# A change to a kernel

A Trainium2 kernel in raw Bass. Each change is traced through the code before it is run; then its result is given, and at the end why.

## The inputs

From the reference program:

~~~python
kernel_name = 'mk_sandwich_d1_jaxref_r8_36f747'
~~~

The reference program's inputs, by name, type and shape:

~~~text
L0_attn_x: float32 [16, 256, 128]
L0_attn_Wqkv: float32 [384, 128]
L0_attn_bqkv: float32 [384]
L0_attn_Wout: float32 [128, 128]
L0_attn_bout: float32 [128]
L0_attn_Wimp: float32 [1, 128]
L0_attn_bimp: float32 [1]
L0_attn_Walpha: float32 [16, 128]
L0_attn_balpha: float32 [16]
L0_attn_spike_threshold: float32 []
L0_attn_log_k: float32 [16]
L0_attn_qk_scale: float32 []
L0_ffn_Wr: float32 [8, 128]
L0_ffn_W1: float32 [8, 128, 512]
L0_ffn_b1: float32 [8, 512]
L0_ffn_Wo: float32 [512, 128]
L0_ffn_bo: float32 [128]
L0_ffn_gamma: float32 [128]
L0_ffn_beta: float32 [128]
~~~

## The kernel

This version passes the check below. Parts that the changes do not touch are left out, as marked.

~~~python
from contextlib import ExitStack
from math import factorial
import concourse.bass as bass
from concourse import mybir
ALU = mybir.AluOpType
ACT = mybir.ActivationFunctionType
F32 = mybir.dt.float32
F16 = mybir.dt.float16
BF16 = mybir.dt.bfloat16
AX = mybir.AxisListType.X
ds = bass.ds
P = 128
LN_EPS = 1e-5
FFN_EPS = 1e-12
M_MIN = 1.00000095367431640625
HS = 16.0
MASKED = -1e30
def sandwich(nc, x, w_all, b_all, wout, bout, thr, log_k, qk_scale, wr, w1, b1, wo, bo, gamma, beta, out):
    N, C = x.shape
    H = log_k.shape[1]
    D = C // H
    NE, _, FI = w1.shape
    NP_ = w_all.shape[1]
    NT = N // P
    TB = 2
    NB = NT // TB
    FC = FI // P
    QI, KI, VI, II, AI = 0, C, 2 * C, 3 * C, 3 * C + 1
    G4 = 4
    NG = NT // G4
    CH = 1024
    CHUNKS = [(0, (0, 1), (0, 1, 2, 3)), (0, (2, 3), (0, 1, 2, 3)), (1, (0, 1), (0, 1)),
              (1, (2, 3), (0, 1)), (1, (0, 1), (2, 3)), (1, (2, 3), (2, 3))]
    NC_ = len(CHUNKS)
    HALVES = 2 * NC_
    YW = H // 2 * (D + 1)
    def heads_of(c):
        tt, rows, quads = CHUNKS[c]
        width = P * (tt + 1)
        got = []
        for bank, r in enumerate(rows):
            for n, g in enumerate(quads):
                got.append((4 * g + r, bank * 512 + n * width, width))
        return got
    ctx = ExitStack()
    with ctx:
        def sb(name, shape, dt=F32):
            return ctx.enter_context(nc.sbuf_tensor(name, shape, dt))
        def ps(name, shape, dt=F32):
            return ctx.enter_context(nc.psum_tensor(name, shape, dt))
        def sem(name):
            return ctx.enter_context(nc.semaphore(name))
        xin = sb("xin", [P, NT, C])
        yatt = xin
        big = sb("big", [P, NT * NP_])
# ... lines 56 to 73 left out
        ident = sb("ident", [P, P])
# ... lines 75 to 79 left out
        st6 = sb("st6", [P, NT, 6])
        mu = sb("mu", [P, NT])
        var = sb("var", [P, NT])
        tmp = sb("tmp", [P, 2, NT])
        nmr = sb("nmr", [P, NT])
        zaf = za[:, :, :, :].rearrange("p a c n -> p (a c n)")
        zbf = zb[:, :, :].rearrange("p c n -> p (c n)")
# ... lines 87 to 101 left out
        w1s = big[:, 0:NE * FI].rearrange("p (e f) -> p e f", e=NE)
# ... lines 103 to 106 left out
        o += C
        wrs = big[:, o:o + NE]
        o += NE
        b1s = big[0:NE, o:o + FI]
        o += FI
        bouts, bos, gams, bets = (big[:, o + n * C:o + (n + 1) * C] for n in range(4))
        o += 4 * C
        xte = big[:, o:o + 2 * G4 * P].rearrange("p (u n) -> p u n", u=2)
        o += 2 * G4 * P
        gel = big[:, o:o + FC * G4 * P].rearrange("p (k n) -> p k n", k=FC)
        o += FC * G4 * P
        oht = big[0:NE, o:o + 2 * G4 * P].rearrange("e (u n) -> e u n", u=2)
        o += 2 * G4 * P
        assert o <= NT * NP_
        GC = G4 * C
        x1 = zaf[:, 0:NT * C].rearrange("p (t n) -> p t n", n=C)
        br = zaf[:, NT * C:2 * NT * C].rearrange("p (t n) -> p t n", n=C)
# ... lines 124 to 127 left out
        hts = ytr
        lg = zbf[:, 4 * GC:4 * GC + G4 * NE].rearrange("p (t e) -> p t e", e=NE)
        lgm = zbf[:, 4 * GC + 64:4 * GC + 64 + G4]
        eqr = zbf[:, 4 * GC + 128:4 * GC + 128 + G4 * NE].rearrange("p (t e) -> p t e", e=NE)
        eqm = zbf[:, 4 * GC + 192:4 * GC + 192 + G4]
        oh = zbf[:, 5 * GC:5 * GC + 2 * G4 * NE].rearrange("p (u t e) -> p u t e", u=2, t=G4)
        ohb = zbf[:, 5 * GC + 64:5 * GC + 64 + G4 * NE].bitcast(BF16).rearrange("p (u t e) -> p u t e", u=2, t=G4)
        rank = zbf[:, 4 * GC + 256:4 * GC + 256 + NE]
        score = [ps(f"score{n}", [P, CH]) for n in range(2)]
        tra = [ps(f"tra{n}", [P, 512]) for n in range(2)]
        bld = ps("bld", [P, 8 * P], F16)
        yps = ps("yps", [P, 512])
        bldf = bld[:, :].bitcast(F32)
# ... lines 141 to 179 left out
        wc_in = sem("wc_in")
# ... lines 181 to 191 left out
        oh_ok = sem("oh_ok")
        oh_tr = sem("oh_tr")
        oht_ok = sem("oht_ok")
        mk_ps = sem("mk_ps")
        xe_ok = sem("xe_ok")
        xe_used = sem("xe_used")
        pre_ps = sem("pre_ps")
        gel_ok = sem("gel_ok")
        dn_ps = sem("dn_ps")
        yf_ok = sem("yf_ok")
        fin_ok = sem("fin_ok")
        out_ok = sem("out_ok")
        c_cp = sem("c_cp")
        hs_ok = sem("hs_ok")
        hln_ok = sem("hln_ok")
        tm_ps = sem("tm_ps")
        stat_c = sem("stat_c")
        root_c = sem("root_c")
        rstd_c = sem("rstd_c")
        nrm_ok = sem("nrm_ok")
        bn_ok = sem("bn_ok")
        dve_b = sem("dve_b")
        x1_ok = sem("x1_ok")
        oh_step = sem("oh_step")
        yr_ok = sem("yr_ok")
        gb_ok = sem("gb_ok")
        block = ctx.enter_context(nc.Block())
        seen = sem("seen")
        CONSTS = 10
        EUC, HYP = 0, 1
        @block.sync
        def _(sp):
            xv = x.rearrange("(t p) n -> p t n", p=P)
            sp.dma_start(xin[:, :, :], xv).then_inc(x_in, 16)
            sp.dma_start(wall[:, :], w_all).then_inc(wa_in, 16)
            sp.dma_start(ball[:, :], b_all.broadcast_to([P, NP_])).then_inc(wa_in, 16)
            sp.dma_start(lk[:, :], log_k.broadcast_to([P, H])).then_inc(cn_in, 16)
            sp.dma_start(sc1[:, 0:1], thr.broadcast_to([P, 1])).then_inc(cn_in, 16)
            sp.dma_start(sc1[:, 1:2], qk_scale.broadcast_to([P, 1])).then_inc(cn_in, 16)
            sp.wait_ge(v_ok, 2 * NB)
            sp.dma_start(wouts, wout).then_inc(wc_in, 16)
            sp.dma_start(bouts, bout.broadcast_to([P, C])).then_inc(wc_in, 16)
            sp.dma_start(wrs, wr).then_inc(wc_in, 16)
            sp.dma_start(w1s, w1.rearrange("e p f -> p e f")).then_inc(wc_in, 16)
            sp.dma_start(wos, wo.rearrange("(k p) n -> p k n", p=P)).then_inc(wc_in, 16)
            sp.dma_start(b1s, b1).then_inc(wc_in, 16)
            sp.dma_start(bos, bo.broadcast_to([P, C])).then_inc(wc_in, 16)
            sp.dma_start(gams, gamma.broadcast_to([P, C])).then_inc(wc_in, 16)
            sp.dma_start(bets, beta.broadcast_to([P, C])).then_inc(wc_in, 16)
            sp.wait_ge(t_ps, NB * HALVES)
            sp.dma_start(x1, xv).then_inc(xc_in, 16)
            ov = out.rearrange("(t p) n -> p t n", p=P)
            with sp.Fori(0, NG) as n:
                sp.wait_ge(fin_ok, n + 1)
                sp.dma_start(ov[:, ds(n * G4, G4), :], x1[:, ds(n * G4, G4), :]).then_inc(out_ok, 16)
            sp.wait_ge(out_ok, 16 * NG)
        def reuse(eng, signal, count):
            if not (isinstance(count, int) and count <= 0):
                eng.wait_ge(signal, count)
        def groups(eng, group):
            group(0, 0)
            group(1, 1)
            with eng.Fori(1, NG // 2) as i:
                group(i * 2, 0)
                group(i * 2 + 1, 1)
        def expert_groups(eng, group):
            group(0, 0)
            group(1, 1)
            with eng.Fori(1, NG // 2 - 1) as i:
                group(i * 2, 0)
                group(i * 2 + 1, 1)
            group(NG - 2, 0)
            group(NG - 1, 1, last=True)
        def items(prev, work):
            if prev and work:
                return [("floor", 0), ("floor", 1), ("mix", 0), ("floor", 2), ("floor", 3), ("mix", 1), ("floor", 4),
                        ("floor", 5), ("mix", 2), ("mix", 3), ("mix", 4), ("mix", 5)]
            return [("floor" if work else "mix", c) for c in range(NC_)]
        def steps(eng, step):
            step(0, 0, has_prev=False, has_two=False)
            step(1, 1, has_two=False)
            step(2, 0)
            with eng.Fori(0, (NB - 4) // 2) as i:
                step(i * 2 + 3, 1)
                step(i * 2 + 4, 0)
            step(NB - 1, 1, build=False)
            step(NB, 0, work=False, build=False)
        @block.gpsimd
        def _(pool):
# ... lines 281 to 295 left out
            TS = 13
# ... lines 297 to 301 left out
                def per_head(a):
                    return a.unsqueeze(3).broadcast_to([P, TB, H, D])
# ... lines 304 to 337 left out
            def factors(b, par, first):
                if not first:
                    pool.wait_ge(x_ok, (b - 1) * NC_)
                nc.gpsimd.tensor_copy(acb[:, par, :].rearrange("p (t h) -> p t h", h=H),
                                      acf[:, ds(b * TB, TB), :]).then_inc(v_ok, 1)
            def values(b, par, first):
                if not first:
                    pool.wait_ge(pv_ok, (b - 1) * HALVES)
                for t in range(TB):
                    last = nc.gpsimd.tensor_copy(
                        vone[:, par, t, :, 0:D],
                        proj[:, ds(b * TB + t, 1), VI:VI + C].rearrange("p a (h d) -> p (a h) d", d=D))
                last.then_inc(v_ok, 1)
            def subtract(b, par, c):
                tt = CHUNKS[c][0]
                pool.wait_ge(sc_ok, b * NC_ + c + 1)
                pool.sem_inc(seen)
                for h, col, width in heads_of(c):
                    v = za[:, par, c, col:col + width]
                    last = nc.gpsimd.tensor_scalar(v, v, -1.0, mxs[:, par, tt * H + h:tt * H + h + 1],
                                                   ALU.mult, ALU.add)
                last.then_inc(sub_ok, 1)
            def step(s, par, has_prev=True, has_two=True, work=True, build=True):
                if work:
                    factors(s, par, not has_prev)
                if build:
                    tokens(s + 1)
                for c in range(NC_):
                    if has_prev:
                        subtract(s - 1, 1 - par, c)
                    if work and c == 3:
                        values(s, par, not has_prev)
            tokens(0)
            steps(pool, step)
            def group1(n, u):
                pool.wait_ge(y_ok, NB)
                reuse(pool, c_tr, n)
                nc.gpsimd.tensor_copy(ycp[:, u, :].rearrange("p (t n) -> p t n", n=C),
                                      yatt[:, ds(n * G4, G4), :]).then_inc(c_cp, 1)
            groups(pool, group1)
            def group2(n, u):
                pool.wait_ge(hs_ok, n + 1)
                nc.gpsimd.tensor_copy(hln[:, ds(n * G4, G4), :],
                                      hs[:, u, :].rearrange("p (t n) -> p t n", n=C)).then_inc(hln_ok, 1)
            groups(pool, group2)
        @block.tensor
        def _(pe):
            pe.wait_ge(const_ok, CONSTS)
            pe.wait_ge(wa_in, 32)
            def group3(n, u):
                pe.wait_ge(xn_ok, n + 1)
                reuse(pe, xnt_ok, n)
                for k in range(G4):
                    last = nc.tensor.transpose(tra[u][:, k * P:(k + 1) * P], xn[:, u, k, :], ident[:, :])
                last.then_inc(xnt_ps, 1)
                pe.wait_ge(xnt_ok, n + 1)
                for k in range(G4):
                    reuse(pe, proj_ok, n * G4)
                    nc.tensor.matmul(score[k // 2][:, (k % 2) * 512:(k % 2) * 512 + NP_],
                                     xnt[:, u, k * P:(k + 1) * P], wall[:, :],
                                     start=True, stop=True).then_inc(proj_ps, 1)
            groups(pe, group3)
            def fill(b, kind, side, idx):
                pe.wait_ge(tok_ok, b + 1)
                pe.wait_ge(opd_ok, idx)
                for g in range(4):
                    for t in range(TB):
                        src = stk[:, t, 2 * side + kind, 4 * g:4 * g + 4, :, :].rearrange("p h s d -> p (h s d)")
                        last = nc.tensor.transpose(bld[:, (g * TB + t) * P:(g * TB + t + 1) * P], src, ident16[:, :])
                last.then_inc(fill_ok, 1)
# ... lines 408 to 444 left out
            def turn(b, par, c):
                pe.wait_ge(sub_ok, b * NC_ + c + 1)
                for j in range(2):
                    k = 2 * c + j
                    reuse(pe, exp_ok, b * HALVES + k - 1)
                    for n in range(4):
                        last = nc.tensor.transpose(tra[j][:, n * P:(n + 1) * P],
                                                   za[:, par, c, j * 512 + n * P:j * 512 + (n + 1) * P], ident[:, :])
                    last.then_inc(t_ps, 1)
# ... lines 454 to 474 left out
            def untangle(b, idx):
                pe.wait_ge(yev_ok, b + 1)
                pe.wait_ge(opd_ok, idx)
                for tt in range(TB):
                    for half in range(2):
                        last = nc.tensor.transpose(bldf[:, (tt * 2 + half) * YW:(tt * 2 + half + 1) * YW],
                                                   ysb[:, (half * TB + tt) * P:(half * TB + tt + 1) * P],
                                                   ident[0:YW, 0:YW])
                last.then_inc(ytr_ps, 1)
# ... lines 484 to 486 left out
                def prod(pos):
                    produce(s, par, work, has_prev, pos)
# ... lines 489 to 558 left out
            pe.wait_ge(y_ok, NB - 1)
            untangle(NB - 1, 4 * NB)
            pe.wait_ge(sc_ok, NB * NC_)
            pe.wait_ge(wc_in, 16 * 9)
            def group4(n, u):
                pe.wait_ge(c_cp, n + 1)
                reuse(pe, c_ev, n)
                for k in range(G4):
                    last = nc.tensor.transpose(tra[u][:, k * P:(k + 1) * P], ycp[:, u, k * P:(k + 1) * P], ident[:, :])
                last.then_inc(c_tr, 1)
                pe.wait_ge(c_ev, n + 1)
                reuse(pe, ao_ok, n)
                for k in range(G4):
                    last = nc.tensor.matmul(score[u][:, k * P:(k + 1) * P], ytr[:, u, k * P:(k + 1) * P], wouts,
                                            start=True, stop=True)
                last.then_inc(c_pj, 1)
            groups(pe, group4)
            pre_bank = [score[0][:, 0:512], score[0][:, 512:1024], score[1][:, 0:512], score[1][:, 512:1024]]
            def route(n, u):
                pe.wait_ge(hs_ok, n + 1)
                reuse(pe, oht_ok, n)
                for k in range(G4):
                    last = nc.tensor.transpose(bldf[:, k * P:(k + 1) * P], hs[:, u, k * P:(k + 1) * P], ident[:, :])
                last.then_inc(h_tr, 1)
                pe.wait_ge(h_ev, n + 1)
                for k in range(G4):
                    last = nc.tensor.matmul(bldf[:, k * NE:(k + 1) * NE], hts[:, u, k * P:(k + 1) * P], wrs,
                                            start=True, stop=True)
                last.then_inc(lg_ps, 1)
                pe.wait_ge(oh_ok, n + 1)
                for k in range(G4):
                    last = nc.tensor.transpose(bldf[0:NE, k * P:(k + 1) * P], oh[:, u, k, :], ident[:, :])
                last.then_inc(oh_tr, 1)
            def spread(n, u, e):
                if e < 2:
                    reuse(pe, xe_ok, n * NE)
                else:
                    pe.wait_ge(xe_ok, n * NE + e - 1)
                for k in range(G4):
                    last = nc.tensor.matmul(tra[e % 2][:, k * P:(k + 1) * P],
                                            ohb[:, u, k, e:e + 1].broadcast_to([P, P]), identb[:, :],
                                            start=True, stop=True)
                last.then_inc(mk_ps, 1)
            def up(n, u):
                pe.wait_ge(oht_ok, n + 1)
                spread(n, u, 0)
                spread(n, u, 1)
                for f in range(FC):
                    reuse(pe, gel_ok, n * FC)
                    nc.tensor.matmul(pre_bank[f], b1s[:, f * P:(f + 1) * P], oht[:, u, :], start=True, stop=False)
                for e in range(NE):
                    pe.wait_ge(xe_ok, n * NE + e + 1)
                    for f in range(FC):
                        last = nc.tensor.matmul(pre_bank[f], w1s[:, e, f * P:(f + 1) * P], xte[:, e % 2, :],
                                                start=False, stop=(e == NE - 1))
                        if e == NE - 1:
                            last.then_inc(pre_ps, 1)
                    if e < NE - 1:
# ... lines 617 to 619 left out
            def down(n):
                pe.wait_ge(gel_ok, (n + 1) * FC)
                reuse(pe, yf_ok, n)
                for k in range(G4):
                    for f in range(FC):
                        last = nc.tensor.matmul(yps[:, k * P:(k + 1) * P], gel[:, f, k * P:(k + 1) * P], wos[:, f, :],
                                                start=(f == 0), stop=(f == FC - 1))
                last.then_inc(dn_ps, 1)
            def expert_group(n, u, last=False):
                up(n, u)
                if not last:
                    route(n + 1, 1 - u)
                down(n)
            route(0, 0)
            expert_groups(pe, expert_group)
        @block.scalar
        def _(act):
            act.wait_ge(dve_a, 1)
            nc.scalar.activation(curv[:, 1, :], curv[:, 0, :], ACT.Exp).then_inc(act_a, 1)
            nc.scalar.activation(sc1[:, 2:3], sc1[:, 1:2], ACT.Exp, scale=-1.0).then_inc(act_a, 1)
            act.wait_ge(act_a, 1)
            nc.scalar.activation(curv[:, 2, :], curv[:, 1, :], ACT.Ln, bias=1.0).then_inc(act_a, 1)
            act.wait_ge(stat_ok, 1)
            nc.scalar.activation(nmr[:, :], var[:, :], ACT.Sqrt).then_inc(root_ok, 1)
            def group5(n, u):
                act.wait_ge(rstd_ok, 1)
                reuse(act, xnt_ps, n)
                for k in range(G4):
                    last = nc.scalar.activation(
                        xn[:, u, k, :], xin[:, ds(n * G4 + k, 1), :].rearrange("p a n -> p (a n)"), ACT.Identity,
                        scale=var[:, ds(n * G4 + k, 1)], bias=nmr[:, ds(n * G4 + k, 1)])
                last.then_inc(xn_ok, 1)
# ... lines 652 to 662 left out
            def evac(par, kind, side, idx):
                act.wait_ge(fill_ok, idx + 1)
                nc.scalar.activation(opd[:, par, 2 * side + kind, :, :].rearrange("p g n -> p (g n)"), bld[:, :],
                                     ACT.Copy).then_inc(opd_ok, 1)
            def log(s, par, c):
                act.wait_ge(z_ok, s * NC_ + c + 1)
                nc.scalar.activation(za[:, par, c, :], za[:, par, c, :], ACT.Ln).then_inc(l_ok, 1)
            def exps(b, c):
                for j in range(2):
                    k = 2 * c + j
                    act.wait_ge(t_ps, b * HALVES + k + 1)
                    reuse(act, pv_ok, b * HALVES + k - 3)
                    nc.scalar.activation(pt[:, k % 4, :], tra[j][:, :], ACT.Exp, scale=-1.0).then_inc(exp_ok, 1)
            def feature_y(b):
                act.wait_ge(pv_ok, (b + 1) * HALVES)
                reuse(act, ytr_ps, b)
                nc.scalar.activation(ysb[:, :], yps[0:YW, :], ACT.Copy).then_inc(yev_ok, 1)
# ... lines 680 to 716 left out
            def group6(n, u):
                act.wait_ge(c_tr, n + 1)
                reuse(act, c_pj, n)
                nc.scalar.activation(ytr[:, u, :], tra[u][:, :], ACT.Copy).then_inc(c_ev, 1)
            groups(act, group6)
            def scaled(dst, src, t):
                return nc.scalar.activation(dst, src.rearrange("p a n -> p (a n)"), ACT.Identity,
                                            scale=var[:, ds(t, 1)], bias=nmr[:, ds(t, 1)])
            def root(stage):
                act.wait_ge(stat_c, stage + 1)
                nc.scalar.activation(nmr[:, :], var[:, :], ACT.Sqrt).then_inc(root_c, 1)
                act.wait_ge(rstd_c, stage + 1)
            def in_place(stage):
                with act.Fori(0, NG) as n:
                    for k in range(G4):
                        t = n * G4 + k
                        last = scaled(br[:, ds(t, 1), :].rearrange("p a n -> p (a n)"), br[:, ds(t, 1), :], t)
                    last.then_inc(nrm_ok, 1)
            root(0)
            in_place(0)
            root(1)
            def feed(n, u):
                for k in range(G4):
                    t = n * G4 + k
                    last = scaled(hs[:, u, k * P:(k + 1) * P], x1[:, ds(t, 1), :], t)
                last.then_inc(hs_ok, 1)
            def route(n, u):
                act.wait_ge(oh_tr, n + 1)
                nc.scalar.activation(oht[:, u, :], bldf[0:NE, :], ACT.Copy).then_inc(oht_ok, 1)
            def gelu(n):
                reuse(act, dn_ps, n)
                for f in range(FC):
                    act.wait_ge(pre_ps, n * FC + f + 1)
                    nc.scalar.activation(gel[:, f, :], [score[0][:, 0:512], score[0][:, 512:1024], score[1][:, 0:512],
                                                        score[1][:, 512:1024]][f], ACT.Gelu).then_inc(gel_ok, 1)
            def expert_group(n, u, last=False, feeds=True):
                if feeds:
                    act.wait_ge(h_tr, n + 1)
                    act.wait_ge(hln_ok, n + 1)
                    feed(n + 2, u)
                gelu(n)
                if not last:
                    route(n + 1, 1 - u)
            feed(0, 0)
            feed(1, 1)
            route(0, 0)
            expert_group(0, 0)
            expert_group(1, 1)
            with act.Fori(1, NG // 2 - 1) as i:
                expert_group(i * 2, 0)
                expert_group(i * 2 + 1, 1)
            expert_group(NG - 2, 0, feeds=False)
            expert_group(NG - 1, 1, last=True, feeds=False)
            root(2)
            in_place(2)
            root(3)
            in_place(3)
        @block.vector
        def _(dve):
            V = nc.vector
            count_a = [0]
            def link(ins):
                count_a[0] += 1
                ins.then_inc(dve_a, 1)
                dve.wait_ge(dve_a, count_a[0])
            count_c = [0]
            def link_c(ins):
                count_c[0] += 1
                ins.then_inc(dve_c, 1)
                dve.wait_ge(dve_c, count_c[0])
            def moments(eps, chain):
                chain(V.tensor_tensor(mu[:, :], st6[:, :, 1], st6[:, :, 4], ALU.add))
                chain(V.tensor_tensor(tmp[:, 0, :], st6[:, :, 1], st6[:, :, 4], ALU.subtract))
                chain(V.tensor_tensor(tmp[:, 1, :], st6[:, :, 2], st6[:, :, 5], ALU.add))
                chain(V.tensor_scalar(mu[:, :], mu[:, :], 0.5, None, ALU.mult))
                chain(V.scalar_tensor_tensor(tmp[:, 0, :], tmp[:, 0, :], 0.25, tmp[:, 0, :], ALU.mult, ALU.mult))
                chain(V.scalar_tensor_tensor(tmp[:, 0, :], tmp[:, 1, :], 1.0 / C, tmp[:, 0, :], ALU.mult, ALU.add))
                return V.tensor_scalar(var[:, :], tmp[:, 0, :], eps, None, ALU.add)
            def inverses(chain):
                chain(V.reciprocal(var[:, :], nmr[:, :]))
                return V.scalar_tensor_tensor(nmr[:, :], mu[:, :], -1.0, var[:, :], ALU.mult, ALU.mult)
            dve.wait_ge(cn_in, 48)
            link(V.scalar_tensor_tensor(curv[:, 0, :], lk[:, :], -1.0, lk[:, :], ALU.mult, ALU.min))
            dve.wait_ge(act_a, 3)
# ... lines 801 to 809 left out
            with dve.Fori(0, NG) as n:
                for k in range(G4):
                    last = V.bn_stats(st6[:, ds(n * G4 + k, 1), :], xin[:, ds(n * G4 + k, 1), :])
                last.then_inc(bn_ok, 1)
            dve.wait_ge(bn_ok, NG)
            def link_b(ins):
                count_b[0] += 1
                ins.then_inc(dve_b, 1)
                dve.wait_ge(dve_b, count_b[0])
# ... lines 819 to 829 left out
            def group7(n, u):
                dve.wait_ge(xnt_ps, n + 1)
                reuse(dve, proj_ps, n * G4)
                V.tensor_copy(xnt[:, u, :], tra[u][:, :]).then_inc(xnt_ok, 1)
                for k in range(G4):
                    dve.wait_ge(proj_ps, n * G4 + k + 1)
                    V.tensor_tensor(proj[:, ds(n * G4 + k, 1), :].rearrange("p a n -> p (a n)"),
                                    score[k // 2][:, (k % 2) * 512:(k % 2) * 512 + NP_], ball[:, :],
                                    ALU.add).then_inc(proj_ok, 1)
# ... lines 839 to 871 left out
            def floor(s, c, bank2, has_prev):
                dve.wait_ge(m_ps, s * NC_ + c + 1)
                if has_prev:
                    dve.wait_ge(z_ok, (s - 1) * NC_ + c + 1)
                V.tensor_scalar(zb[:, c, :], bank2[:, :], -M_MIN * HS * HS, 0.0, ALU.add,
                                ALU.max).then_inc(w_ok, 1)
            def normalise(b):
                dve.wait_ge(ytr_ps, b + 1)
                V.reciprocal(rin[:, :], yv[:, :, D]).then_inc(yn_step, 1)
                dve.wait_ge(yn_step, b * 2 + 1)
                rv = rin[:, :].rearrange("p (t h) -> p t h", h=H)
                V.tensor_tensor(rv, rv, spk[:, ds(b * TB, TB)].unsqueeze(2).broadcast_to([P, TB, H]),
                                ALU.mult).then_inc(yn_step, 1)
                dve.wait_ge(yn_step, b * 2 + 2)
                V.tensor_tensor(yatt[:, ds(b * TB, TB), :].rearrange("p t (h d) -> p (t h) d", d=D), yv[:, :, 0:D],
                                rin[:, :].unsqueeze(2).broadcast_to([P, TB * H, D]), ALU.mult).then_inc(y_ok, 1)
# ... lines 888 to 904 left out
            def add_roots(s, par, c):
                dve.wait_ge(s_ok, s * NC_ + c + 1)
                V.tensor_tensor(za[:, par, c, :], za[:, par, c, :], zb[:, c, :], ALU.add).then_inc(z_ok, 1)
            def step(s, par, has_prev=True, has_two=True, work=True, build=True):
                sums = {8: (0,), 9: (1, 2), 10: (3, 4), 11: (5,)} if has_prev and work else {}
                for pos, (kind, c) in enumerate(items(has_prev, work)):
# ... lines 911 to 920 left out
                        add_roots(s, par, n)
            steps(dve, step)
            normalise(NB - 1)
            dve.wait_ge(wc_in, 16 * 9)
            def group8(n, u):
                dve.wait_ge(c_pj, n + 1)
                V.tensor_tensor(br[:, ds(n * G4, G4), :], score[u][:, 0:512].rearrange("p (t n) -> p t n", n=C),
                                bouts.unsqueeze(1).broadcast_to([P, G4, C]), ALU.add).then_inc(ao_ok, 1)
                dve.wait_ge(ao_ok, n + 1)
                for k in range(G4):
                    last = V.bn_stats(st6[:, ds(n * G4 + k, 1), :], br[:, ds(n * G4 + k, 1), :])
                last.then_inc(bn_ok, 1)
            groups(dve, group8)
            dve.wait_ge(bn_ok, 2 * NG)
            moments(LN_EPS, link_c).then_inc(stat_c, 1)
            dve.wait_ge(root_c, 1)
            inverses(link_c).then_inc(rstd_c, 1)
            dve.wait_ge(xc_in, 16)
            with dve.Fori(0, NG) as n:
                dve.wait_ge(nrm_ok, n + 1)
                V.tensor_tensor(x1[:, ds(n * G4, G4), :], x1[:, ds(n * G4, G4), :], br[:, ds(n * G4, G4), :],
                                ALU.add).then_inc(x1_ok, 1)
                dve.wait_ge(x1_ok, n + 1)
                for k in range(G4):
# ... lines 945 to 950 left out
            link_c(last)
            dve.wait_ge(root_c, 2)
            inverses(link_c).then_inc(rstd_c, 1)
            OS = 6
            def route(n, u):
                dve.wait_ge(h_tr, n + 1)
                V.tensor_copy(hts[:, u, :], bldf[:, :]).then_inc(h_ev, 1)
                dve.wait_ge(lg_ps, n + 1)
                V.tensor_copy(lg, bldf[:, 0:G4 * NE].rearrange("p (t e) -> p t e", e=NE)).then_inc(oh_step, 1)
                dve.wait_ge(oh_step, n * OS + 1)
                V.tensor_reduce(lgm, lg, AX, ALU.max).then_inc(oh_step, 1)
                dve.wait_ge(oh_step, n * OS + 2)
                V.tensor_tensor(lg, lg, lgm.unsqueeze(2).broadcast_to([P, G4, NE]), ALU.is_equal).then_inc(oh_step, 1)
                dve.wait_ge(oh_step, n * OS + 3)
                V.tensor_tensor(eqr, lg, rank.unsqueeze(1).broadcast_to([P, G4, NE]), ALU.mult).then_inc(oh_step, 1)
                dve.wait_ge(oh_step, n * OS + 4)
                V.tensor_reduce(eqm, eqr, AX, ALU.max).then_inc(oh_step, 1)
                dve.wait_ge(oh_step, n * OS + 5)
                V.tensor_tensor(ohb[:, u, :, :], eqr, eqm.unsqueeze(2).broadcast_to([P, G4, NE]),
                                ALU.is_equal).then_inc(oh_step, 1)
                V.tensor_tensor(oh[:, u, :, :], eqr, eqm.unsqueeze(2).broadcast_to([P, G4, NE]),
                                ALU.is_equal).then_inc(oh_ok, 1)
            def select(n, u):
                for e in range(NE):
                    dve.wait_ge(mk_ps, n * NE + e + 1)
                    if e < 2:
                        reuse(dve, pre_ps, n * FC)
                    else:
                        dve.wait_ge(xe_used, n * (NE - 1) + e - 1)
                    V.tensor_tensor(xte[:, e % 2, :], hts[:, u, :], tra[e % 2][:, :], ALU.mult).then_inc(xe_ok, 1)
            def finish(n):
                dve.wait_ge(dn_ps, n + 1)
                g = br[:, ds(n * G4, G4), :]
                V.tensor_tensor(g, yps[:, :].rearrange("p (t n) -> p t n", n=C),
                                bos.unsqueeze(1).broadcast_to([P, G4, C]), ALU.add).then_inc(yf_ok, 1)
                dve.wait_ge(yf_ok, n + 1)
                dve.wait_ge(hln_ok, n + 1)
                V.tensor_tensor(g, g, hln[:, ds(n * G4, G4), :], ALU.add).then_inc(yr_ok, 1)
                dve.wait_ge(yr_ok, n + 1)
                for k in range(G4):
                    last = V.bn_stats(st6[:, ds(n * G4 + k, 1), :], br[:, ds(n * G4 + k, 1), :])
                last.then_inc(bn_ok, 1)
            def expert_group(n, u, last=False):
                select(n, u)
                if not last:
                    route(n + 1, 1 - u)
                finish(n)
            route(0, 0)
            expert_groups(dve, expert_group)
            dve.wait_ge(bn_ok, 4 * NG)
            moments(FFN_EPS, link_c).then_inc(stat_c, 1)
            dve.wait_ge(root_c, 3)
            inverses(link_c).then_inc(rstd_c, 1)
            with dve.Fori(0, NG) as n:
                g = br[:, ds(n * G4, G4), :]
                dve.wait_ge(nrm_ok, n + NG + 1)
                V.tensor_tensor(g, g, gams.unsqueeze(1).broadcast_to([P, G4, C]), ALU.mult).then_inc(gb_ok, 1)
                dve.wait_ge(gb_ok, n * 2 + 1)
                V.tensor_tensor(g, g, bets.unsqueeze(1).broadcast_to([P, G4, C]), ALU.add).then_inc(gb_ok, 1)
                dve.wait_ge(gb_ok, n * 2 + 2)
                for k in range(G4):
                    last = V.bn_stats(st6[:, ds(n * G4 + k, 1), :], br[:, ds(n * G4 + k, 1), :])
                last.then_inc(bn_ok, 1)
            dve.wait_ge(bn_ok, 5 * NG)
            moments(LN_EPS, link_c).then_inc(stat_c, 1)
            dve.wait_ge(root_c, 4)
            inverses(link_c).then_inc(rstd_c, 1)
            with dve.Fori(0, NG) as n:
                dve.wait_ge(nrm_ok, n + 2 * NG + 1)
                V.tensor_tensor(x1[:, ds(n * G4, G4), :], x1[:, ds(n * G4, G4), :], br[:, ds(n * G4, G4), :],
                                ALU.add).then_inc(fin_ok, 1)
def kernel(**inputs):
    import numpy as np
    import concourse.bacc as bacc
    from concourse import mybir as _mybir
    from concourse.bass_utils import run_bass_kernel_spmd
    a = {k.replace("L0_", ""): np.asarray(v) for k, v in inputs.items()}
    shape = a["attn_x"].shape
    c = shape[-1]
    data = {
        "x": a["attn_x"].reshape(-1, c),
        "w_all": np.concatenate([a["attn_Wqkv"], a["attn_Wimp"], a["attn_Walpha"]], 0).T,
        "b_all": np.concatenate([a["attn_bqkv"], a["attn_bimp"], a["attn_balpha"]], 0).reshape(1, -1),
        "wout": a["attn_Wout"].T,
        "bout": a["attn_bout"].reshape(1, -1),
        "thr": a["attn_spike_threshold"].reshape(1, 1),
        "log_k": a["attn_log_k"].reshape(1, -1),
        "qk_scale": a["attn_qk_scale"].reshape(1, 1),
        "wr": a["ffn_Wr"].T,
        "w1": a["ffn_W1"],
        "b1": a["ffn_b1"],
        "wo": a["ffn_Wo"],
        "bo": a["ffn_bo"].reshape(1, -1),
        "gamma": a["ffn_gamma"].reshape(1, -1),
        "beta": a["ffn_beta"].reshape(1, -1),
    }
    nc = bacc.Bacc("TRN2", target_bir_lowering=False, num_devices=1)
    arrays, args = {}, []
    for name, v in data.items():
        v = np.ascontiguousarray(v)
        arrays["in_" + name] = v
        args.append(nc.dram_tensor("in_" + name, v.shape, _mybir.dt.from_np(v.dtype), kind="ExternalInput").ap())
    out = nc.dram_tensor("out_x", data["x"].shape, _mybir.dt.float32, kind="ExternalOutput").ap()
    sandwich(nc, *args, out)
    r = run_bass_kernel_spmd(nc, [arrays], core_ids=[0])
    return r.results[0]["out_x"].reshape(shape)
~~~

## The check

Each version is built for the chip and then run in the instruction-level simulator with its race detector on. The run must end, and the outputs must be finite and agree with the reference within bounds. A version can fail by a data race, a semaphore race, a deadlock, NaN or inf, wrong values, a read of memory that it has not written, or a refusal by the build. The simulator fills memory that was never written with NaN and refuses most reads of bytes that still belong to an earlier tile. The race detector takes semaphore waits and drains, with what follows from them, as order. Queue order serves between TensorE's matmuls and transposes, except in the row-tile case below; on another engine it does not order a compute instruction's write after an earlier compute instruction's read, whatever the distance. It also counts as data races, when nothing orders them, two engines on one PSUM bank and 32-partition quadrant, reads included; two matmuls from different row tiles of one tiling mode into one bank and quadrant; and two Pool instructions in which different Q7 cores both read or both write the same 16 partitions, the cores being counted from each operand's start partition. A wait on an engine's compute instruction covers its earlier compute instructions. Most reads of SBUF or PSUM bytes last written under another tensor's name are refused, padding included.

## Change 1, to the kernel above

~~~diff
--- before.py
+++ after.py
@@ -14,6 +14,7 @@
 FFN_EPS = 1e-12
 M_MIN = 1.00000095367431640625
 HS = 16.0
+WS = 64.0
 MASKED = -1e30
 def sandwich(nc, x, w_all, b_all, wout, bout, thr, log_k, qk_scale, wr, w1, b1, wo, bo, gamma, beta, out):
     N, C = x.shape
@@ -107,16 +108,28 @@
         o += C
         wrs = big[:, o:o + NE]
         o += NE
-        b1s = big[0:NE, o:o + FI]
+        LO = 32
+        b1s = big[0:LO + NE, o:o + FI]
         o += FI
         bouts, bos, gams, bets = (big[:, o + n * C:o + (n + 1) * C] for n in range(4))
         o += 4 * C
-        xte = big[:, o:o + 2 * G4 * P].rearrange("p (u n) -> p u n", u=2)
-        o += 2 * G4 * P
-        gel = big[:, o:o + FC * G4 * P].rearrange("p (k n) -> p k n", k=FC)
-        o += FC * G4 * P
-        oht = big[0:NE, o:o + 2 * G4 * P].rearrange("e (u n) -> e u n", u=2)
-        o += 2 * G4 * P
+        GT = G4 * P
+        xte = big[:, o:o + 2 * GT].bitcast(F16).rearrange("p (u s n) -> p u s n", u=2, s=2)
+        o += 2 * GT
+        gel = big[:, o:o + FC * GT].rearrange("p (k n) -> p k n", k=FC)
+        o += FC * GT
+        oht = big[0:LO + NE, o:o + GT].bitcast(F16).rearrange("e (u n) -> e u n", u=2)
+        o += GT
+        w1h = big[:, o:o + NE * FI // 2].bitcast(F16).rearrange("p (e f) -> p e f", e=NE)
+        o += NE * FI // 2
+        b16 = big[0:LO + NE, o:o + FI // 2].bitcast(F16)
+        o += FI // 2
+        ht16 = big[:, o:o + 2 * GT].bitcast(F16).rearrange("p (u s n) -> p u s n", u=2, s=2)
+        o += 2 * GT
+        gst = big[:, o:o + G4 * 6].rearrange("p (t n) -> p t n", n=6)
+        o += G4 * 6
+        gmu, gvar, gnmr, gt0, gt1 = (big[:, o + n * G4:o + (n + 1) * G4] for n in range(5))
+        o += 5 * G4
         assert o <= NT * NP_
         GC = G4 * C
         x1 = zaf[:, 0:NT * C].rearrange("p (t n) -> p t n", n=C)
@@ -130,8 +143,13 @@
         lgm = zbf[:, 4 * GC + 64:4 * GC + 64 + G4]
         eqr = zbf[:, 4 * GC + 128:4 * GC + 128 + G4 * NE].rearrange("p (t e) -> p t e", e=NE)
         eqm = zbf[:, 4 * GC + 192:4 * GC + 192 + G4]
-        oh = zbf[:, 5 * GC:5 * GC + 2 * G4 * NE].rearrange("p (u t e) -> p u t e", u=2, t=G4)
-        ohb = zbf[:, 5 * GC + 64:5 * GC + 64 + G4 * NE].bitcast(BF16).rearrange("p (u t e) -> p u t e", u=2, t=G4)
+        OW = LO + NE
+        oh = zbf[:, 5 * GC:5 * GC + 2 * G4 * OW].rearrange("p (u t e) -> p u t e", u=2, t=G4)
+        o = 5 * GC + 2 * G4 * OW
+        ohb = zbf[:, o:o + G4 * NE].bitcast(BF16).rearrange("p (u t e) -> p u t e", u=2, t=G4)
+        o += G4 * NE
+        w1l = zbf[:, o:o + NE * FI // 2].bitcast(F16).rearrange("p (e f) -> p e f", e=NE)
+        assert o + NE * FI // 2 <= NC_ * CH
         rank = zbf[:, 4 * GC + 256:4 * GC + 256 + NE]
         score = [ps(f"score{n}", [P, CH]) for n in range(2)]
         tra = [ps(f"tra{n}", [P, 512]) for n in range(2)]
@@ -214,7 +232,15 @@
         x1_ok = sem("x1_ok")
         oh_step = sem("oh_step")
         yr_ok = sem("yr_ok")
-        gb_ok = sem("gb_ok")
+        w16_step = sem("w16_step")
+        w16_ok = sem("w16_ok")
+        h16_ok = sem("h16_ok")
+        oh_zero = sem("oh_zero")
+        ln_step = sem("ln_step")
+        stat_g = sem("stat_g")
+        root_g = sem("root_g")
+        rstd_g = sem("rstd_g")
+        nrm_g = sem("nrm_g")
         block = ctx.enter_context(nc.Block())
         seen = sem("seen")
         CONSTS = 10
@@ -234,7 +260,8 @@
             sp.dma_start(wrs, wr).then_inc(wc_in, 16)
             sp.dma_start(w1s, w1.rearrange("e p f -> p e f")).then_inc(wc_in, 16)
             sp.dma_start(wos, wo.rearrange("(k p) n -> p k n", p=P)).then_inc(wc_in, 16)
-            sp.dma_start(b1s, b1).then_inc(wc_in, 16)
+            sp.dma_start(b1s[0:NE, :], b1).then_inc(wc_in, 16)
+            sp.dma_start(b1s[LO:LO + NE, :], b1).then_inc(wc_in, 16)
             sp.dma_start(bos, bo.broadcast_to([P, C])).then_inc(wc_in, 16)
             sp.dma_start(gams, gamma.broadcast_to([P, C])).then_inc(wc_in, 16)
             sp.dma_start(bets, beta.broadcast_to([P, C])).then_inc(wc_in, 16)
@@ -375,6 +402,19 @@
                 nc.gpsimd.tensor_copy(ycp[:, u, :].rearrange("p (t n) -> p t n", n=C),
                                       yatt[:, ds(n * G4, G4), :]).then_inc(c_cp, 1)
             groups(pool, group1)
+            def scaled_halves(w, high, low, k0):
+                nc.gpsimd.tensor_scalar(w, w, WS, 0.0, ALU.mult, ALU.add).then_inc(w16_step, 1)
+                pool.wait_ge(w16_step, k0 + 1)
+                nc.gpsimd.tensor_scalar(high, w, 1.0, 0.0, ALU.mult, ALU.add).then_inc(w16_step, 1)
+                pool.wait_ge(w16_step, k0 + 2)
+                return nc.gpsimd.tensor_tensor(low, w, high, ALU.subtract)
+            pool.wait_ge(wc_in, 16 * 10)
+            scaled_halves(w1s, w1h, w1l, 0).then_inc(w16_ok, 1)
+            nc.gpsimd.memset(b16, 0.0).then_inc(w16_step, 1)
+            pool.wait_ge(w16_step, 3)
+            b_low = b16[LO:LO + NE, :]
+            nc.gpsimd.tensor_scalar(b16[0:NE, :], b1s[0:NE, :], WS, 0.0, ALU.mult, ALU.add).then_inc(w16_ok, 1)
+            scaled_halves(b1s[LO:LO + NE, :], b_low, b_low, 3).then_inc(w16_ok, 1)
             def group2(n, u):
                 pool.wait_ge(hs_ok, n + 1)
                 nc.gpsimd.tensor_copy(hln[:, ds(n * G4, G4), :],
@@ -559,7 +599,7 @@
             pe.wait_ge(y_ok, NB - 1)
             untangle(NB - 1, 4 * NB)
             pe.wait_ge(sc_ok, NB * NC_)
-            pe.wait_ge(wc_in, 16 * 9)
+            pe.wait_ge(wc_in, 16 * 10)
             def group4(n, u):
                 pe.wait_ge(c_cp, n + 1)
                 reuse(pe, c_ev, n)
@@ -587,7 +627,7 @@
                 last.then_inc(lg_ps, 1)
                 pe.wait_ge(oh_ok, n + 1)
                 for k in range(G4):
-                    last = nc.tensor.transpose(bldf[0:NE, k * P:(k + 1) * P], oh[:, u, k, :], ident[:, :])
+                    last = nc.tensor.transpose(bldf[0:OW, k * P:(k + 1) * P], oh[:, u, k, :], ident[:, :])
                 last.then_inc(oh_tr, 1)
             def spread(n, u, e):
                 if e < 2:
@@ -605,12 +645,13 @@
                 spread(n, u, 1)
                 for f in range(FC):
                     reuse(pe, gel_ok, n * FC)
-                    nc.tensor.matmul(pre_bank[f], b1s[:, f * P:(f + 1) * P], oht[:, u, :], start=True, stop=False)
+                    nc.tensor.matmul(pre_bank[f], b16[:, f * P:(f + 1) * P], oht[:, u, :], start=True, stop=False)
                 for e in range(NE):
                     pe.wait_ge(xe_ok, n * NE + e + 1)
                     for f in range(FC):
-                        last = nc.tensor.matmul(pre_bank[f], w1s[:, e, f * P:(f + 1) * P], xte[:, e % 2, :],
-                                                start=False, stop=(e == NE - 1))
+                        for w, half in ((w1h, 0), (w1h, 1), (w1l, 0)):
+                            last = nc.tensor.matmul(pre_bank[f], w[:, e, f * P:(f + 1) * P], xte[:, e % 2, half, :],
+                                                    start=False, stop=(e == NE - 1 and w is w1l))
                         if e == NE - 1:
                             last.then_inc(pre_ps, 1)
                     if e < NE - 1:
@@ -631,6 +672,7 @@
                     route(n + 1, 1 - u)
                 down(n)
             route(0, 0)
+            pe.wait_ge(w16_ok, 3)
             expert_groups(pe, expert_group)
         @block.scalar
         def _(act):
@@ -742,35 +784,44 @@
                 last.then_inc(hs_ok, 1)
             def route(n, u):
                 act.wait_ge(oh_tr, n + 1)
-                nc.scalar.activation(oht[:, u, :], bldf[0:NE, :], ACT.Copy).then_inc(oht_ok, 1)
+                nc.scalar.activation(oht[:, u, :], bldf[0:OW, :], ACT.Copy).then_inc(oht_ok, 1)
             def gelu(n):
                 reuse(act, dn_ps, n)
                 for f in range(FC):
                     act.wait_ge(pre_ps, n * FC + f + 1)
                     nc.scalar.activation(gel[:, f, :], [score[0][:, 0:512], score[0][:, 512:1024], score[1][:, 0:512],
-                                                        score[1][:, 512:1024]][f], ACT.Gelu).then_inc(gel_ok, 1)
-            def expert_group(n, u, last=False, feeds=True):
+                                                        score[1][:, 512:1024]][f], ACT.Gelu,
+                                         scale=1.0 / WS).then_inc(gel_ok, 1)
+            def polish(n):
+                for half in range(2):
+                    act.wait_ge(stat_g, n * 2 + half + 1)
+                    nc.scalar.activation(gnmr, gvar, ACT.Sqrt).then_inc(root_g, 1)
+                    act.wait_ge(rstd_g, n * 2 + half + 1)
+                    for k in range(G4):
+                        v = br[:, ds(n * G4 + k, 1), :].rearrange("p a n -> p (a n)")
+                        last = nc.scalar.activation(v, v, ACT.Identity, scale=gvar[:, k:k + 1], bias=gnmr[:, k:k + 1])
+                    last.then_inc(nrm_g, 1)
+            def expert_group(n, u, last=False, feeds=True, first=False):
                 if feeds:
                     act.wait_ge(h_tr, n + 1)
                     act.wait_ge(hln_ok, n + 1)
                     feed(n + 2, u)
+                if not first:
+                    polish(n - 1)
                 gelu(n)
                 if not last:
                     route(n + 1, 1 - u)
             feed(0, 0)
             feed(1, 1)
             route(0, 0)
-            expert_group(0, 0)
+            expert_group(0, 0, first=True)
             expert_group(1, 1)
             with act.Fori(1, NG // 2 - 1) as i:
                 expert_group(i * 2, 0)
                 expert_group(i * 2 + 1, 1)
             expert_group(NG - 2, 0, feeds=False)
             expert_group(NG - 1, 1, last=True, feeds=False)
-            root(2)
-            in_place(2)
-            root(3)
-            in_place(3)
+            polish(NG - 1)
         @block.vector
         def _(dve):
             V = nc.vector
@@ -784,17 +835,19 @@
                 count_c[0] += 1
                 ins.then_inc(dve_c, 1)
                 dve.wait_ge(dve_c, count_c[0])
-            def moments(eps, chain):
-                chain(V.tensor_tensor(mu[:, :], st6[:, :, 1], st6[:, :, 4], ALU.add))
-                chain(V.tensor_tensor(tmp[:, 0, :], st6[:, :, 1], st6[:, :, 4], ALU.subtract))
-                chain(V.tensor_tensor(tmp[:, 1, :], st6[:, :, 2], st6[:, :, 5], ALU.add))
-                chain(V.tensor_scalar(mu[:, :], mu[:, :], 0.5, None, ALU.mult))
-                chain(V.scalar_tensor_tensor(tmp[:, 0, :], tmp[:, 0, :], 0.25, tmp[:, 0, :], ALU.mult, ALU.mult))
-                chain(V.scalar_tensor_tensor(tmp[:, 0, :], tmp[:, 1, :], 1.0 / C, tmp[:, 0, :], ALU.mult, ALU.add))
-                return V.tensor_scalar(var[:, :], tmp[:, 0, :], eps, None, ALU.add)
-            def inverses(chain):
-                chain(V.reciprocal(var[:, :], nmr[:, :]))
-                return V.scalar_tensor_tensor(nmr[:, :], mu[:, :], -1.0, var[:, :], ALU.mult, ALU.mult)
+            def moments(eps, chain, stats=(st6, mu, var, tmp[:, 0, :], tmp[:, 1, :])):
+                st, m, v, t0, t1 = stats
+                chain(V.tensor_tensor(m[:, :], st[:, :, 1], st[:, :, 4], ALU.add))
+                chain(V.tensor_tensor(t0, st[:, :, 1], st[:, :, 4], ALU.subtract))
+                chain(V.tensor_tensor(t1, st[:, :, 2], st[:, :, 5], ALU.add))
+                chain(V.tensor_scalar(m[:, :], m[:, :], 0.5, None, ALU.mult))
+                chain(V.scalar_tensor_tensor(t0, t0, 0.25, t0, ALU.mult, ALU.mult))
+                chain(V.scalar_tensor_tensor(t0, t1, 1.0 / C, t0, ALU.mult, ALU.add))
+                return V.tensor_scalar(v[:, :], t0, eps, None, ALU.add)
+            def inverses(chain, stats=(mu, var, nmr)):
+                m, v, r = stats
+                chain(V.reciprocal(v[:, :], r[:, :]))
+                return V.scalar_tensor_tensor(r[:, :], m[:, :], -1.0, v[:, :], ALU.mult, ALU.mult)
             dve.wait_ge(cn_in, 48)
             link(V.scalar_tensor_tensor(curv[:, 0, :], lk[:, :], -1.0, lk[:, :], ALU.mult, ALU.min))
             dve.wait_ge(act_a, 3)
@@ -921,7 +974,9 @@
                         add_roots(s, par, n)
             steps(dve, step)
             normalise(NB - 1)
-            dve.wait_ge(wc_in, 16 * 9)
+            V.memset(oh, 0.0).then_inc(oh_zero, 1)
+            dve.wait_ge(oh_zero, 1)
+            dve.wait_ge(wc_in, 16 * 10)
             def group8(n, u):
                 dve.wait_ge(c_pj, n + 1)
                 V.tensor_tensor(br[:, ds(n * G4, G4), :], score[u][:, 0:512].rearrange("p (t n) -> p t n", n=C),
@@ -965,19 +1020,27 @@
                 V.tensor_tensor(eqr, lg, rank.unsqueeze(1).broadcast_to([P, G4, NE]), ALU.mult).then_inc(oh_step, 1)
                 dve.wait_ge(oh_step, n * OS + 4)
                 V.tensor_reduce(eqm, eqr, AX, ALU.max).then_inc(oh_step, 1)
+                V.tensor_copy(ht16[:, u, 0, :], hts[:, u, :]).then_inc(h16_ok, 1)
+                dve.wait_ge(h16_ok, n * 2 + 1)
+                V.tensor_tensor(ht16[:, u, 1, :], hts[:, u, :], ht16[:, u, 0, :], ALU.subtract).then_inc(h16_ok, 1)
                 dve.wait_ge(oh_step, n * OS + 5)
                 V.tensor_tensor(ohb[:, u, :, :], eqr, eqm.unsqueeze(2).broadcast_to([P, G4, NE]),
                                 ALU.is_equal).then_inc(oh_step, 1)
-                V.tensor_tensor(oh[:, u, :, :], eqr, eqm.unsqueeze(2).broadcast_to([P, G4, NE]),
-                                ALU.is_equal).then_inc(oh_ok, 1)
-            def select(n, u):
-                for e in range(NE):
+                for first in (0, LO):
+                    last = V.tensor_tensor(oh[:, u, :, first:first + NE], eqr,
+                                           eqm.unsqueeze(2).broadcast_to([P, G4, NE]), ALU.is_equal)
+                last.then_inc(oh_ok, 1)
+            def select(n, u, experts):
+                dve.wait_ge(h16_ok, (n + 1) * 2)
+                for e in experts:
                     dve.wait_ge(mk_ps, n * NE + e + 1)
                     if e < 2:
                         reuse(dve, pre_ps, n * FC)
                     else:
                         dve.wait_ge(xe_used, n * (NE - 1) + e - 1)
-                    V.tensor_tensor(xte[:, e % 2, :], hts[:, u, :], tra[e % 2][:, :], ALU.mult).then_inc(xe_ok, 1)
+                    V.tensor_tensor(xte[:, e % 2, :, :], ht16[:, u, :, :],
+                                    tra[e % 2][:, :].unsqueeze(1).broadcast_to([P, 2, GT]),
+                                    ALU.mult).then_inc(xe_ok, 1)
             def finish(n):
                 dve.wait_ge(dn_ps, n + 1)
                 g = br[:, ds(n * G4, G4), :]
@@ -987,38 +1050,62 @@
                 dve.wait_ge(hln_ok, n + 1)
                 V.tensor_tensor(g, g, hln[:, ds(n * G4, G4), :], ALU.add).then_inc(yr_ok, 1)
                 dve.wait_ge(yr_ok, n + 1)
-                for k in range(G4):
-                    last = V.bn_stats(st6[:, ds(n * G4 + k, 1), :], br[:, ds(n * G4 + k, 1), :])
+                stats(n)
+            def stats(n):
+                for k in range(G4):
+                    last = V.bn_stats(gst[:, k:k + 1, :], br[:, ds(n * G4 + k, 1), :])
                 last.then_inc(bn_ok, 1)
-            def expert_group(n, u, last=False):
-                select(n, u)
+            LS = 16
+            def linked(base):
+                count = [base]
+                def chain(ins):
+                    count[0] = count[0] + 1
+                    ins.then_inc(ln_step, 1)
+                    dve.wait_ge(ln_step, count[0])
+                return chain
+            gstats = (gst, gmu, gvar, gt0, gt1)
+            ginv = (gmu, gvar, gnmr)
+            def polish(n, part):
+                g = br[:, ds(n * G4, G4), :]
+                base = n * LS
+                if part == 0:
+                    dve.wait_ge(bn_ok, 3 * NG + n * 2 + 1)
+                    moments(FFN_EPS, linked(base), gstats).then_inc(stat_g, 1)
+                elif part == 1:
+                    dve.wait_ge(root_g, n * 2 + 1)
+                    inverses(linked(base + 6), ginv).then_inc(rstd_g, 1)
+                elif part == 2:
+                    chain = linked(base + 7)
+                    dve.wait_ge(nrm_g, n * 2 + 1)
+                    chain(V.tensor_tensor(g, g, gams.unsqueeze(1).broadcast_to([P, G4, C]), ALU.mult))
+                    chain(V.tensor_tensor(g, g, bets.unsqueeze(1).broadcast_to([P, G4, C]), ALU.add))
+                    stats(n)
+                    dve.wait_ge(bn_ok, 3 * NG + n * 2 + 2)
+                    moments(LN_EPS, chain, gstats).then_inc(stat_g, 1)
+                elif part == 3:
+                    dve.wait_ge(root_g, n * 2 + 2)
+                    inverses(linked(base + 15), ginv).then_inc(rstd_g, 1)
+                else:
+                    dve.wait_ge(nrm_g, n * 2 + 2)
+                    V.tensor_tensor(x1[:, ds(n * G4, G4), :], x1[:, ds(n * G4, G4), :], g, ALU.add).then_inc(fin_ok, 1)
+            def expert_group(n, u, last=False, first=False):
+                for part, experts in enumerate(((0, 1, 2), (3, 4), (5,), (6,), (7,))):
+                    select(n, u, experts)
+                    if not first:
+                        polish(n - 1, part)
                 if not last:
                     route(n + 1, 1 - u)
                 finish(n)
             route(0, 0)
-            expert_groups(dve, expert_group)
-            dve.wait_ge(bn_ok, 4 * NG)
-            moments(FFN_EPS, link_c).then_inc(stat_c, 1)
-            dve.wait_ge(root_c, 3)
-            inverses(link_c).then_inc(rstd_c, 1)
-            with dve.Fori(0, NG) as n:
-                g = br[:, ds(n * G4, G4), :]
-                dve.wait_ge(nrm_ok, n + NG + 1)
-                V.tensor_tensor(g, g, gams.unsqueeze(1).broadcast_to([P, G4, C]), ALU.mult).then_inc(gb_ok, 1)
-                dve.wait_ge(gb_ok, n * 2 + 1)
-                V.tensor_tensor(g, g, bets.unsqueeze(1).broadcast_to([P, G4, C]), ALU.add).then_inc(gb_ok, 1)
-                dve.wait_ge(gb_ok, n * 2 + 2)
-                for k in range(G4):
-                    last = V.bn_stats(st6[:, ds(n * G4 + k, 1), :], br[:, ds(n * G4 + k, 1), :])
-                last.then_inc(bn_ok, 1)
-            dve.wait_ge(bn_ok, 5 * NG)
-            moments(LN_EPS, link_c).then_inc(stat_c, 1)
-            dve.wait_ge(root_c, 4)
-            inverses(link_c).then_inc(rstd_c, 1)
-            with dve.Fori(0, NG) as n:
-                dve.wait_ge(nrm_ok, n + 2 * NG + 1)
-                V.tensor_tensor(x1[:, ds(n * G4, G4), :], x1[:, ds(n * G4, G4), :], br[:, ds(n * G4, G4), :],
-                                ALU.add).then_inc(fin_ok, 1)
+            expert_group(0, 0, first=True)
+            expert_group(1, 1)
+            with dve.Fori(1, NG // 2 - 1) as i:
+                expert_group(i * 2, 0)
+                expert_group(i * 2 + 1, 1)
+            expert_group(NG - 2, 0)
+            expert_group(NG - 1, 1, last=True)
+            for part in range(5):
+                polish(NG - 1, part)
 def kernel(**inputs):
     import numpy as np
     import concourse.bacc as bacc
~~~

### Trace

1. Hunks in order.
- `WS = 64.0`.
- `big` views: `b1s` grows to 40 partitions, `xte` and `oht` become F16; new `w1h`, `b16`, `ht16`, `gst`, `gmu`..`gt1`.
- `zbf` views: `oh` widens to `OW`, `ohb` moves, new `w1l`.
- `gb_ok` removed, nine semaphores added.
- SP loads `b1` twice; `wc_in` totals 160.
- Pool scales and splits `w1s` and `b1s`; `w16_step`, `w16_ok`.
- PE: `wc_in` 160, transpose into `bldf[0:OW]`, F16 matmuls, `w16_ok` wait.
- ACT: `oht` copy, Gelu scale, `polish` replaces `root(2)`..`in_place(3)`.
- DVE: `memset(oh)`, `ht16`, split `select`, per-group `polish`.

2. Shapes. `ycp` slices give C = 128; four `pre_bank` give FC = 4; the expert lists give NE = 8, OW = 40. NP_ = 384 + 1 + H, 401 for the H = 16 of `heads_of`. New `big` offset: 4096 (`w1s`) + 512 + 128 + 8 + 512 + 512 + 1024 + 2048 + 512 + 2048 + 256 + 1024 + 44 = 12724, against NT*401 = 12832 if NT = 32. Lines 103 to 106 are not printed, so the total is not certain. `zbf`: 2560 + 320 + 32 + 2048 = 4960 <= 6144.

3. `wc_in`. Ten DMAs give 160; PE, DVE and Pool all wait for the full 160. The two `b1` loads land on partitions 0-7 and 32-39. Partitions 8-31 of `b1s` are never read.

4. Does Pool overwrite `big` or `zb` bytes still in use? The writes follow `group1`, which has `pool.wait_ge(y_ok, NB)`. `y_ok` comes from `normalise(NB - 1)`, the DVE instruction after all attention steps, itself behind `ytr_ps` and `yev_ok`, so earlier ACT and DVE reads of `zb` are covered. Pool's reads of `proj` in `values` precede its `c_cp` increments; `reuse(pool, c_tr, n)` follows from them through `pe.wait_ge(c_cp, n + 1)`. `w1l` starts at 2912, above `rank` at 2304.

5. Pool chain on `w1s`. `w16_step` goes 1, 2, each awaited; the subtract reads `w` and `high` after both. All operands start at partition 0. The memset makes 3, awaited, which covers the subtract. Then `b16[0:NE]` from `b1s[0:NE]` raises `w16_ok` to 2 with no wait after it.

6. The next instruction scales `b1s[32:40]` in place (`w16_step` 4), unordered against the previous one. Is this the Pool core rule? With cores counted from each operand's start partition, the first has core 0 on partitions from 0, the second core 0 on partitions from 32: different 16-partition groups. Against earlier 128-partition instructions, where core 2 served 32-47: the memset of `b16`, on 40 partitions and issued after them, is awaited (step 5), which covers them too. The wait for 4 covers both instructions. `high` is written (5, awaited), then `tensor_tensor(low, w, high)` runs in place with both inputs at partition 32. `b_low` ends as residual; rows 0-7 hold the high half, rows 8-31 zero. `pe.wait_ge(w16_ok, 3)` is the full count.

7. `V.memset(oh, 0.0)` stands directly after `normalise(NB - 1)`. Is a read of `zb` by DVE left unordered before this write? `oh` is `zbf[2560:2880]`, in chunk 2 of `zb`. Last DVE read: `add_roots(NB-1, par, 2)`, raising `z_ok`. ACT's `log` waits on it, and the attention chain leads to `dve.wait_ge(ytr_ps, b + 1)`. `normalise` also waits `yn_step` on its own instructions, covering all earlier DVE work. The last instruction of `normalise` touches `yv`, `rin`, `yatt`; definitions of `yv` and `rin` are left out. `oh_zero` orders the later `is_equal` writes.

8. `ht16[:, u]` in `route(n)`. The copy reads `hts`, written by DVE earlier; the `lg_ps` wait follows from `h_ev`. `h16_ok` 2n+1 orders the subtract, 2n+2 orders `select`. Overwrite against `select(n-2)`: `oh_step` waits inside `route(n)` cover earlier DVE reads. `hts[:, u]` rewritten in `route(n+2)` after `select(n)` awaited `h16_ok`. The `oh_step` count stays six per group.

9. `oht`: ACT copies fp32 PSUM to F16 SBUF, 40 partitions; `bldf[0:40]` is fully written by four transposes of `oh`, whose columns 8-31 are zero. Bias matmul has K = 40 from partition 0, F16 on both sides. It follows `spread`, and precedes K = 128 matmuls into the same bank; K = 40 replaces K = 8, so the tile mode differs from the 128-row ones, and the check's exception is for one tiling mode only. `stop` and `pre_ps` sit on the last `w1l` matmul. Lines 617 to 619 (`xe_used`) are left out.

10. `polish` counts. `ln_step`: part 0 six, part 1 one (7), part 2 two plus six (15), part 3 one (16) = LS. `bn_ok`: 3*NG before the experts; `finish(0)` gives 3NG+1, part 2 of group 0 gives 3NG+2, `finish(1)` 3NG+3. In DVE order `finish(0)`, `polish(0)`, `finish(1)`: matches `3 * NG + n * 2 + 1`, `+ 2`. `stat_g`, `root_g`, `rstd_g`, `nrm_g` each get two per group.

11. Shared `gst`, `gmu`, `gvar`, `gnmr`. `stats` in part 2 overwrites `gst` read in part 0: chain waits cover. `finish(n+1)` overwrites `gst` after part 2's chain waits. Part 2 writes `gmu` after `nrm_g`, which follows `rstd_g` on the instruction reading `gmu`. `gvar` written in part 2 after `nrm_g` 2n+1 (ACT reads done); in the next part 0 after part 4's `nrm_g` 2n+2. The reciprocal writes `gvar` after `root_g`. ACT's second Sqrt writes `gnmr` after `stat_g` 2n+2, which follows `nrm_g` 2n+1. The next group's Sqrt follows `nrm_g` 2n+2 likewise. Every reuse is held.

12. Deadlock? Group 1: ACT does `feed(3)`, `polish(0)`, `gelu(1)`. DVE `select(1, (0,1,2))` needs `mk_ps`, `pre_ps` 4 and `xe_used`; PE `up(1)` needs `oht_ok` 2, from ACT `route(1)` before `feed(3)`. PE order is `up(0)`, `route(1)`, `down(0)`, `up(1)`; `down(0)` needs `gelu(0)`, already issued. `feed(3)` needs `h_tr` 2 and `hln_ok` 2, both earlier. ACT `polish(0)` needs only DVE parts 0-3, whose selects need PE only. `gelu(1)` needs expert 7, after part 3. Last group: DVE `finish(NG-1)` then five parts, against ACT `polish(NG - 1)` after `gelu`. No cycle.

13. `x1` group n-1 is written in part 4; ACT `feed(n-1)` read it earlier and `nrm_g` covers that. `fin_ok` reaches NG. `br` writes by ACT follow `bn_ok` through `stat_g`; `hln` overlap is left out.

14. Values. 64*(x_h w_h + x_l w_h + x_h w_l + b) is scaled by 1/64 before Gelu; the dropped term is near 2^-22 relative. The mask is 0 or 1, exact in F16. Routing logits stay fp32.

15. Weighing. No fault was traced. Residual risks: the `big` assert with a margin near 108 elements, a build refusal of mixed dtypes on Pool, and the Pool core rule. The riskiest new access is Pool's work on partitions 32-39, closed by `pool.wait_ge(w16_step, 3)` and the `k0` waits. The forecast is a pass.

Verdict before the run: it passes the check (chance of passing: 66 in 100).

### Result

The version failed with a data race.

~~~text
RaceCondition: Serialization hazard (Pool instruction with Q7 core 0 reading SBUF partitions 32-47 then Pool instruction with Q7 core 2 reading SBUF partitions 32-47): the earlier instruction is Pool instruction #815 and engine Pool is only synchronized with Pool instructions through #814 when the current instruction issues; two Q7 cores both reading, or both writing, the same 16 SBUF partitions at the same time can corrupt data and hang the Pool engine (seen on trn2 hardware). Make the Pool engine wait for the earlier instruction's completion before it issues the current one.
Earlier instruction:
I-788 :  PL TensorTensor wait:S[w16_step]>=5 out=[dt.float16@big_set+844048:[[25664, 8], [1, 512]]] in=[dt.float32@big_set+415368:[[12832, 8], [1, 512]], dt.float16@big_set+844048:[[25664, 8], [1, 512]]] op=AluOpType.subtract  update:S[w16_ok]++1
Current instruction:
I-790 :  PL TensorCopy wait:S[hs_ok]>=1 out=[dt.float32@za_set+8192:[[12288, 128], [1, 512]]] in=[dt.float32@zb_set:[[6144, 128], [1, 512]]]  update:S[hln_ok]++1
~~~

## Trying a fix

The message names two Pool instructions. I-788 is the last subtract of `scaled_halves(b1s[LO:LO + NE, :], b_low, b_low, 3)`: wait `w16_step` >= 5, `w16_ok` + 1, eight partitions. Its offset 415368 is 32 * 12832 + 4744, so its operands start at partition 32 and core 0 reads 32-47. I-790 is the first `tensor_copy` of `group2`, on 128 partitions, where core 2 reads 32-47. Its only wait is `hs_ok` >= 1, raised by ACT's `feed(0, 0)`, which does not follow the subtract; Pool is synchronised through #814 and the subtract is #815. The added bias split at `LO` sets it off. Pool has to wait for the third `w16_ok` before `group2`. The other Pool accesses at `LO` are followed by awaited counts 4 and 5, and the preceding row 0-7 scale also uses core 0 only.

~~~diff
--- before.py
+++ after.py
@@ -416,4 +416,5 @@
             nc.gpsimd.tensor_scalar(b16[0:NE, :], b1s[0:NE, :], WS, 0.0, ALU.mult, ALU.add).then_inc(w16_ok, 1)
             scaled_halves(b1s[LO:LO + NE, :], b_low, b_low, 3).then_inc(w16_ok, 1)
+            pool.wait_ge(w16_ok, 3)
             def group2(n, u):
                 pool.wait_ge(hs_ok, n + 1)
~~~

`w16_ok` reaches exactly 3, the last increment being the subtract's own, so every `group2` copy is issued after it completes. All three increments come from earlier Pool instructions, so the wait cannot close a cycle, and no memory is added. The build and the `big` assert already passed. What remains is a second fault in the expert groups or `polish`, which the stop at the first `hln` copy may have hidden; their printed counts and buffer reuses hold when recounted. Chance of passing: 84 in 100.

The patched version passed the check.

The pass confirms that Pool's wait for the third `w16_ok` removes the reported hazard and that no further fault shows in the check; the patched version was not run on a chip. The wait is a completion wait on the subtract, so it cures the fault. It gives up only the overlap of that subtract with the first `group2` copy, which the rule forbids. The bias split stays whole, and no printed line needs the same mend.

## Why change 1 failed

The rule is the check's: cores are counted from each operand's start partition, and two Pool instructions in which different cores both read, or both write, the same 16 partitions need order, even where they share no bytes. In the passing kernel the first `group2` copy followed `group1` copies that also start at partition 0, so each core met only its own partitions and this rule asked for no wait. The message reports the hazard as seen on trn2 hardware.

The trace in hindsight. Step 6 raised the right rule and tested one side only: "Against earlier 128-partition instructions, where core 2 served 32-47". It then closed with "`pe.wait_ge(w16_ok, 3)` is the full count", which holds TensorE and not Pool. No step visited the Pool instruction after the subtract. It was assumed that waits in front of the partition-32 work were enough.

The diff's own context lines showed the gap: `def group2` follows directly, with `hs_ok` as its only wait. Step 15 is therefore false where it calls Pool's work on partitions 32-39 "closed by `pool.wait_ge(w16_step, 3)` and the `k0` waits". Those waits order that work after the memset and put its own steps in order, and nothing orders the last one before its successor.

The space totals of step 2 hold: the message's row stride of 12832 confirms NT = 32, so 12724 fits, and 4960 fits in 6144. The `LS` count of step 10 holds as well. The patched version added one Pool wait and passed, so the check found no second fault.

To carry over. When a change adds a Pool instruction whose operands start at a partition other than 0, check the Pool instructions that may still overlap it on either side, those after it as well as those before. Where different cores both read, or both write, the same 16 partitions, the check needs the later instruction to be ordered after the earlier one's completion. A wait by another engine on the earlier one's semaphore counts only if a wait that Pool makes before the later instruction follows from it.
